# A change to a kernel

A Trainium2 kernel in raw Bass. Each change is traced through the code before it is run; then its result is given, and at the end why.

## The inputs

From the reference program:

~~~python
kernel_name = 'mk_xattn_ffn_d2_seqx_r8_8b9961'
~~~

The reference program's inputs, by name, type and shape:

~~~text
x: float32 [32, 64, 512]
ctx_4096: float32 [32, 64, 512]
mask_1x1xSxS2_ff0: float32 [1, 1, 64, 64]
L0_xattn_Wq_w: float32 [512, 512]
L0_xattn_Wq_b: float32 [512]
L0_xattn_Wk_w: float32 [512, 512]
L0_xattn_Wk_b: float32 [512]
L0_xattn_fn_w: float32 [512]
L0_xattn_qn_w: float32 [512]
L0_xattn_kn_w: float32 [512]
L0_ffn_c1_w: float32 [16, 512]
L0_ffn_c2_w: float32 [1792, 16]
L0_ffn_w1: float32 [1792, 512]
L0_ffn_w2t: float32 [1792, 512]
L1_xattn_Wq: float32 [4096, 512]
L1_xattn_Wk: float32 [1024, 512]
L1_xattn_Wv: float32 [1024, 512]
L1_xattn_Wo: float32 [512, 4096]
L1_xattn_q_norm_w: float32 [128]
L1_xattn_k_norm_w: float32 [128]
L1_ffn_weight: float32 [512, 512]
L1_ffn_bias: float32 [512]
L1_ffn_centroids: float32 [64, 512]
L1_ffn_assignments: int32 [512]
~~~

## The kernel

This version passes the check below. Parts that the changes do not touch are left out, as marked.

~~~python
from contextlib import ExitStack
import numpy as np
import concourse.bass as bass
from concourse import mybir
F32 = mybir.dt.float32
F32R = mybir.dt.float32r
BF16 = mybir.dt.bfloat16
F16 = mybir.dt.float16
I32 = mybir.dt.int32
ALU = mybir.AluOpType
ACT = mybir.ActivationFunctionType
AX = mybir.AxisListType
P = 128
D = 512
KD = D // P
ROWS = 2048
S = 64
CHUNK = 512
TPC = CHUNK // P
NCH = ROWS // CHUNK
NT = ROWS // P
INTER = 1792
NI = INTER // P
QC = 448
NQ = INTER // QC
# ... lines 26 to 30 left out
KVH = 8
HD = 128
G = H // KVH
# ... lines 34 to 54 left out
def split_mm(pe, out, a_hi, a_lo, b_hi, b_lo, first, last):
    pe.matmul(out, a_hi, b_hi, start=first, stop=False)
    pe.matmul(out, a_lo, b_hi, start=False, stop=False)
    return pe.matmul(out, a_hi, b_lo, start=False, stop=last)
class Prep:
    def __init__(self, nc, ctx, mem):
        self.m = mem
        sem = lambda n: ctx.enter_context(nc.semaphore(n))
# ... lines 63 to 67 left out
    def dve_stats(self, dve, p, cn, tiles=range(TPC), up=ACT_UP, combine=True):
        m = self.m
        for t in tiles:
            ins = dve.bn_stats(m.ln_st[:, t, :], m.x[:, bass.ts(cn * TPC + t, D)])
# ... lines 72 to 76 left out
    def dve_combine(self, dve, p, up=ACT_UP):
# ... lines 78 to 85 left out
        dve.tensor_scalar(m.ln_ve[:, :], m.ln_mv[:, :, 1], LN_EPS, up ** -2, ALU.add, ALU.mult).then_inc(self.var, 1)
# ... lines 87 to 92 left out
    def act_norm(self, act, p, cn, tiles=range(TPC)):
# ... lines 94 to 97 left out
        for t in tiles:
            ins = act.activation(m.xln[:, t, :], m.x[:, bass.ts(cn * TPC + t, D)], ACT.Identity, bias=m.ln_sh[:, t:t + 1],
# ... lines 100 to 109 left out
    def act_hi(self, act, p, banks, xT_hi, ks=range(KD)):
        for k in ks:
            act.wait_ge(self.ps, self.turn(p) * KD + k + 1)
            act.copy(xT_hi[:, k, :], banks[k][:, :]).then_inc(self.hi, 1)
    def dve_lo(self, dve, p, banks, xT_hi, xT_lo, ks=range(KD)):
        for k in ks:
            dve.wait_ge(self.hi, self.turn(p) * KD + k + 1)
            dve.tensor_tensor(xT_lo[:, k, :], banks[k][:, :], xT_hi[:, k, :], ALU.subtract).then_inc(self.lo, 1)
# ... lines 118 to 121 left out
def persistent(nc, ctx):
# ... lines 123 to 125 left out
    m.xT_hi, m.xT_lo = sb("xT_hi", [P, KD, CHUNK], F16), sb("xT_lo", [P, KD, CHUNK], F16)
# ... lines 127 to 141 left out
    m.wqh_ok, m.wql_ok, m.wkvh_ok, m.wkvl_ok, m.s_cTh, m.s_cTl = (
        ctx.enter_context(nc.semaphore(n)) for n in ("l1_wq_hi_ok", "l1_wq_ok", "l1_wkv_hi_ok", "l1_wkv_ok", "l1_cT_hi_ok",
# ... lines 144 to 150 left out
    m.cT0_hi, m.cT0_lo, m.wq_hi, m.wq_lo, m.wkv_hi, m.wkv_lo, m.wo_hi, m.wo_lo = (
        m.w16[:, e - h:e].rearrange("p (k f) -> p k f", k=KD) for h, e in zip(halves, ends))
    m.bank = [ctx.enter_context(nc.psum_tensor(f"bank{i}", [P, 512], F32)) for i in range(8)]
    return m
def l0_attention(nc, ctx, big_ctx, m, prep, fw, a):
# ... lines 156 to 161 left out
    bq_bank, bk_bank, bxT, b_prep, bqT, bkT, b_s, b_att = m.bank
# ... lines 163 to 191 left out
    NP, PW = 7, NI * D // 7
# ... lines 193 to 200 left out
    xT_hi, cT_hi, qT_hi, kT_hi = (xT4_hi[:, :, n * P:(n + 1) * P] for n in range(4))
    xT_lo, cT_lo, qT_lo, kT_lo = (xT4_lo[:, :, n * P:(n + 1) * P] for n in range(4))
# ... lines 203 to 218 left out
    s_s, s_nmx, s_p, s_rden = sem("s_ps"), sem("scores_max_steps"), sem("prob_ok"), sem("rden_ok")
# ... lines 220 to 239 left out
    blk = lambda bank: bank[:, :].rearrange("p (k s) -> p k s", k=KD)
# ... lines 241 to 251 left out
    def sp_steps(sp):
        def load_x(n):
            if n:
                sp.wait_ge(x_in, n * 16)
            sp.dma_start(m.x[:, bass.ts(n, D)], x_rows[n]).then_inc(x_in, 16)
# ... lines 257 to 260 left out
        def load_c(n):
            if n:
                sp.wait_ge(c_in_, n * 16)
            sp.dma_start(craw[:, bass.ts(n % 2, D)], c_rows[n]).then_inc(c_in_, 16)
        halves = [slice(0, 2), slice(2, 4)]
        load_cT(0)
        for e, ks in enumerate(halves):
            sp.dma_start(w_raw[1][:, ks, :], a.l0_wk[:, ks, :]).then_inc(wk_in[e], 16)
        load_x(0)
        for e, ks in enumerate(halves):
# ... lines 271 to 283 left out
        for n in range(2, NT):
# ... lines 285 to 300 left out
            if n - 1 in MAX2_AT:
# ... lines 302 to 304 left out
                sp.dma_start(w2_raw[e % 2], a.w2[:, bass.ts(e, PW)]).then_inc(w2_in[e % 2], 16)
    def pool_steps(pool):
# ... lines 307 to 316 left out
        def weigh(n):
# ... lines 318 to 322 left out
            pool.tensor_tensor(cw[:, :], craw[:, bass.ts(n % 2, D)], fnw, ALU.mult).then_inc(s_cw, 1)
        roots = iter(range(1, 4 * NT + 1))
        def root(out, mean, down, eps, done):
            pool.tensor_scalar(out, mean, down, eps, ALU.mult, ALU.add).then_inc(s_rve, 1)
# ... lines 327 to 336 left out
        def tile_roots(n):
# ... lines 338 to 343 left out
            pool.tensor_tensor(three, sums[:, 1:4], eps3[:, :], ALU.add).then_inc(s_rve, 1)
# ... lines 345 to 351 left out
        def features_lo(n):
            pool.wait_ge(s_f, n + 1)
            pool.tensor_tensor(f_lo[:, bass.ts(n % F_RING, D)], cw[:, :], f_hi[:, bass.ts(n % F_RING, D)],
# ... lines 355 to 391 left out
        def split_w1(s):
            cols = bass.ts(s, W1P // 2)
            pool.wait_ge(w1h_ok, s + 1)
            pool.tensor_tensor(fw.w1_lo[:, cols], w1_piece(s), fw.w1_hi[:, cols], ALU.subtract).then_inc(w1l_ok, 1)
# ... lines 396 to 411 left out
        def split_c2(half):
            cols = bass.ts(half, INTER // 2)
# ... lines 414 to 419 left out
            pool.tensor_tensor(fw.c2st[64:96, cols], fw.c2_raw[64:96, cols], fw.c2st[64:96, cols], ALU.subtract)\
# ... lines 421 to 423 left out
    def act_steps(act, before_exps):
        def squares_c(n):
# ... lines 426 to 432 left out
            act.activation(sq, craw[:, bass.ts(n % 2, D)], ACT.Square, scale=MEAN, accum_out=css(n)).then_inc(s_css, 1)
        def normalise(n):
# ... lines 435 to 440 left out
            act.activation(xn[:, :], m.x[:, bass.ts(n, D)], ACT.Identity, bias=sh(n), scale=rs(n)).then_inc(s_xn, 1)
        def features(n):
# ... lines 443 to 445 left out
            act.copy(f_hi[:, bass.ts(n % F_RING, D)], cw[:, :]).then_inc(s_f, 1)
        def rows_T(n):
            act.wait_ge(s_xT, n + 1)
            act.copy(xT_hi[:, :, :], blk(bxT)).then_inc(s_xTh, 1)
# ... lines 450 to 484 left out
        def split_w1(s):
            act.wait_ge(s_w1s, s + 2)
            act.copy(fw.w1_hi[:, bass.ts(s, W1P // 2)], w1_piece(s)).then_inc(w1h_ok, 1)
        def first_rows(n):
            t = NORM_AT[n]
            act.wait_ge(prep.shift, 1)
            act.activation(m.xln[:, t, :], m.x[:, bass.ts(t, D)], ACT.Identity, bias=m.ln_sh[:, t:t + 1],
# ... lines 492 to 511 left out
        def body(n, first=False, ahead=True, project=True):
# ... lines 513 to 542 left out
            if n in PREP_AT:
                t = PREP_AT[n]
                act.wait_ge(prep.ps, t + 1)
                act.copy(m.xT_hi[:, :, t * P:(t + 1) * P], blk(b_prep)).then_inc(prep.hi, 1)
# ... lines 547 to 583 left out
    def dve_steps(dve, before_last):
        def statistics(n):
# ... lines 586 to 588 left out
            dve.bn_stats(st[:, :], m.x[:, bass.ts(n, D)]).then_inc(s_ve, 1)
# ... lines 590 to 593 left out
        def rows_T(n):
            dve.wait_ge(s_xTh, n + 1)
            dve.tensor_tensor(xT_lo[:, :, :], blk(bxT), xT_hi[:, :, :], ALU.subtract).then_inc(s_xTl, 1)
        def key_bias(n):
            dve.wait_ge(s_k, n + 1)
            wait_features_root(dve, n)
            dve.scalar_tensor_tensor(kb[:, :], bk_bank[:, :], crs(n), bk, ALU.mult, ALU.add).then_inc(s_kb, 1)
        def query_bias(n):
            dve.wait_ge(s_q, n + 1)
            dve.tensor_tensor(qb[:, :], bq_bank[:, :], bq, ALU.add).then_inc(s_qb, 1)
# ... lines 604 to 612 left out
        def attended(n):
            dve.wait_ge(s_att, n + 1)
            dve.wait_ge(s_rden, n + 1)
            xt = m.x[:, bass.ts(n, D)]
            dve.scalar_tensor_tensor(xt, b_att[:, :], rden[:, :], xt, ALU.mult, ALU.add).then_inc(s_x, 1)
        def scores(n):
            dve.wait_ge(s_s, n + 1)
            dve.wait_ge(s_root, n + 1)
            dve.scalar_tensor_tensor(prob[:, :], b_s[:, 0:P], qrs(n), off[:, :], ALU.mult, ALU.add).then_inc(s_nmx, 1)
# ... lines 622 to 642 left out
        def body(n, first=False, ahead=True, project=True):
# ... lines 644 to 667 left out
            if n in PREP_AT:
                t = PREP_AT[n]
                cols = slice(t * P, (t + 1) * P)
                dve.wait_ge(prep.hi, t + 1)
                dve.tensor_tensor(m.xT_lo[:, :, cols], blk(b_prep), m.xT_hi[:, :, cols], ALU.subtract)\
# ... lines 673 to 696 left out
        def w1_scales():
# ... lines 698 to 703 left out
            dve.tensor_scalar(w1_pow[:, :].bitcast(I32), w1_top[:, :].bitcast(I32), EXP_BITS, None, ALU.bitwise_and)\
# ... lines 705 to 718 left out
        def w2_scales():
# ... lines 720 to 724 left out
            dve.tensor_scalar(w2_top[:, 0:1].bitcast(I32), w2_top[:, 1:2].bitcast(I32), EXP_BITS, None, ALU.bitwise_and)\
# ... lines 726 to 767 left out
    def pe_steps(pe, filler):
# ... lines 769 to 773 left out
        def project_k(n, first=False, ks=range(KD)):
            if 0 in ks:
                pe.wait_ge(s_cTl, n + 1)
            for k in ks:
                if first:
                    pe.wait_ge(wl_ok, k + 1)
                ins = split_mm(pe, bk_bank[:, :], cT_hi[:, k, :], cT_lo[:, k, :], w_hi[1][:, k, :], w_lo[1][:, k, :],
# ... lines 781 to 783 left out
        def project_q(n, first=False):
            pe.wait_ge(s_xTl, n + 1)
            for k in range(KD):
                if first:
                    pe.wait_ge(wl_ok, KD + k + 1)
                ins = split_mm(pe, bq_bank[:, :], xT_hi[:, k, :], xT_lo[:, k, :], w_hi[0][:, k, :], w_lo[0][:, k, :],
# ... lines 790 to 801 left out
        def attend(n):
# ... lines 803 to 805 left out
            row = bass.ts(n % F_RING, D)
            split_mm(pe, b_att[:, :], pT_hi[:, :], pT_lo[:, :], f_hi[:, row], f_lo[:, row], True, True).then_inc(s_att, 1)
        def body(n, first=False, ahead=True, project=True):
# ... lines 809 to 818 left out
            for k in range(KD):
                ins = split_mm(pe, b_s[:, 0:P], qT_hi[:, k, :], qT_lo[:, k, :], kT_hi[:, k, :], kT_lo[:, k, :],
                               k == 0, k == KD - 1)
            ins.then_inc(s_s, 1)
# ... lines 823 to 878 left out
    l0.sp, l0.pool, l0.act, l0.dve, l0.pe = sp_steps, pool_steps, act_steps, dve_steps, pe_steps
    l0.sems, l0.wide, l0.w2_raw, l0.w2_in, l0.w2_scale = a0_sems, wide, w2_raw, w2_in, w2_scale
    l0.s_w2m, l0.w2_maxima = s_w2m, NP
    l0.s_q, l0.s_s, l0.s_att, l0.s_x, l0.s_xTl, l0.s_qb, l0.s_kb = s_q, s_s, s_att, s_x, s_xTl, s_qb, s_kb
    l0.s_kTl, l0.s_pTl, l0.s_cw, l0.s_kn, l0.s_qss, l0.w1l_ok, l0.cl_ok = s_kTl, s_pTl, s_cw, s_kn, s_qss, w1l_ok, cl_ok
    return l0
def weight_scales(dve, m, n, cols):
    dve.wait_ge(m.s_ws, n * 5 + 1)
    dve.tensor_scalar(m.wtop[:, 0:cols], m.wtop[:, 0:cols], TINY, None, ALU.max).then_inc(m.s_ws, 1)
    dve.wait_ge(m.s_ws, n * 5 + 2)
    dve.tensor_scalar(m.wpow[:, 0:cols].bitcast(I32), m.wtop[:, 0:cols].bitcast(I32), EXP_BITS, None,
                      ALU.bitwise_and).then_inc(m.s_ws, 1)
    dve.wait_ge(m.s_ws, n * 5 + 3)
    dve.tensor_scalar(m.winv[:, 0:cols], m.wpow[:, 0:cols], 1.0 / TOP, None, ALU.mult).then_inc(m.s_ws, 1)
    dve.wait_ge(m.s_ws, n * 5 + 4)
    dve.reciprocal(m.wscale[:, 0:cols], m.winv[:, 0:cols]).then_inc(m.s_ws, 1)
# ... lines 895 to 906 left out
def stage_l0_attention_sparse_ffn(nc, m, prep, fw, r, a):
    with ExitStack() as ctx:
        sb = lambda n, s, d=F32: ctx.enter_context(nc.sbuf_tensor("f0_" + n, s, d))
        sem = lambda n: ctx.enter_context(nc.semaphore("f0_" + n))
# ... lines 911 to 913 left out
        bank = m.bank
        i_banks, h_banks, o_banks = bank[0:2], bank[2:5], bank[6:8]
        low_bank, first_low, wmax_bank = bank[5], bank[3], bank[6]
# ... lines 917 to 921 left out
        PW = NI * D // NP
# ... lines 923 to 934 left out
        desc_i, desc = small[:, 0:SPARSE].bitcast(I32), small[:, SPARSE:SPARSE + SPARSE // 2].bitcast(BF16)
# ... lines 936 to 955 left out
        quarter = lambda q: slice(q * QC, (q + 1) * QC)
        half_cols = lambda e: slice(e * NH * P, (e + 1) * NH * P)
        @block.sync
        def _(sp):
# ... lines 960 to 979 left out
            def rows_T(k, t):
                at, rows = k * TPC + t, slice(t * P, (t + 1) * P)
                to_hi, to_lo = (m.xT1_hi, m.xT1_lo) if k == 3 else (m.xT_hi, m.xT_lo)
# ... lines 983 to 987 left out
                sp.dma_start_transpose(to_hi[:, :, rows], xr_hi[:, t, :]).then_inc(s_xT, 16)
                sp.wait_ge(s_xrl, at + 1)
                sp.dma_start_transpose(to_lo[:, :, rows], xr_lo[:, t, :]).then_inc(s_xT, 16)
# ... lines 991 to 1022 left out
        def _(pool):
# ... lines 1024 to 1033 left out
            def split_w2(n):
                cols = slice(n * PW, (n + 1) * PW)
                pool.wait_ge(wh_ok, n + 1)
                pool.tensor_tensor(w2_lo[:, cols], raw[n], w2_hi[:, cols], ALU.subtract).then_inc(wl_ok, 1)
# ... lines 1038 to 1076 left out
        def _(act):
# ... lines 1078 to 1090 left out
            def low_hi(n):
                act.wait_ge(s_low, low_turn(n))
                act.activation(low[:, bass.ts(n % TPC, P)], low_bank[0:RK3, 0:P], ACT.Copy, scale=LOW_DOWN).then_inc(s_lowh, 1)
# ... lines 1094 to 1134 left out
            for h_ in range(2):
                cols = slice(h_ * HD, (h_ + 1) * HD)
                ins = act.activation(m.wkv_hi[:, :, cols], r.kv[:, :, cols], ACT.Copy, scale=m.wscale[:, 1 + h_:2 + h_])
# ... lines 1138 to 1142 left out
        def _(dve):
# ... lines 1144 to 1167 left out
            def add_out(n):
                dve.wait_ge(s_og, 2 * (n + 1))
                xt = m.x[:, bass.ts(n, D)]
                dve.scalar_tensor_tensor(xt, o_banks[n % 2][:, :], fw.w_out[:, :], xt, ALU.mult, ALU.add).then_inc(s_x, 1)
            def low_lo(n, cols, from_bank):
                dve.wait_ge(s_lowh, low_turn(n))
                dve.scalar_tensor_tensor(low[32:64, cols], from_bank, LOW_DOWN, low[32:64, cols], ALU.mult,
                                         ALU.subtract).then_inc(s_lowl, 1)
            l0.dve(dve, lambda: low_lo(0, slice(0, CHUNK), first_low[32:64, :]))
            def largest_half(col, half, part):
                dve.tensor_reduce(m.wpart[:, col + half:col + half + 1], part.rearrange("p k f -> p (k f)")[:, bass.ts(half, KD * D // 2)],
# ... lines 1179 to 1224 left out
            for n in range(NT):
# ... lines 1226 to 1228 left out
                if TPC <= n + 1 < NT:
                    low_lo(n + 1, bass.ts((n + 1) % TPC, P), low_bank[32:64, 0:P])
# ... lines 1231 to 1248 left out
            for h_ in range(2):
                cols = slice(h_ * HD, (h_ + 1) * HD)
                ins = dve.scalar_tensor_tensor(m.wkv_lo[:, :, cols], r.kv[:, :, cols], m.wscale[:, 1 + h_:2 + h_],
                                               m.wkv_hi[:, :, cols], ALU.mult, ALU.subtract)
# ... lines 1253 to 1263 left out
        def _(pe):
            def block_scores(n, q):
# ... lines 1266 to 1269 left out
                pe.matmul(i_banks[q % 2][:, 0:QC], low[:, bass.ts(n % TPC, P)], c2st[:, quarter(q)], start=True,
                          stop=True).then_inc(s_i, 1)
            def hidden(n, q):
                e, rows = n * NQ + q, bass.ts(n % TPC, P)
# ... lines 1274 to 1279 left out
                for k in range(KD):
                    ins = split_mm(pe, h_bank(e)[:, 0:QC], m.xT_hi[:, k, rows], m.xT_lo[:, k, rows],
                                   w1_hi[:, k, quarter(q)], w1_lo[:, k, quarter(q)], k == 0, k == KD - 1)
                ins.then_inc(s_h, 1)
            def low_rank(n):
                rows = bass.ts(n % TPC, P)
# ... lines 1286 to 1288 left out
                for k in range(KD):
                    ins = split_mm(pe, low_bank[0:RK3, 0:P], c1_hi[:, k, :], c1_lo[:, k, :], m.xT_hi[:, k, rows],
                                   m.xT_lo[:, k, rows], k == 0, k == KD - 1)
                ins.then_inc(s_low, 1)
            def out_half(n, e):
# ... lines 1294 to 1296 left out
                for j in range(e * NH, (e + 1) * NH):
                    cols = slice(j * D, (j + 1) * D)
                    ins = split_mm(pe, o_banks[n % 2][:, :], hT_hi[:, j, :], hT_lo[:, j, :], w2_hi[:, cols], w2_lo[:, cols],
                                   j == 0, j == NI - 1)
                ins.then_inc(s_og, 1)
            def first_out_half(e):
                pe.wait_ge(s_hT[e], 32)
                pe.wait_ge(wh_ok, (4, NP)[e])
                for j in range(e * NH, (e + 1) * NH):
                    cols = slice(j * D, (j + 1) * D)
                    pe.matmul(o_banks[0][:, :], hT_hi[:, j, :], w2_hi[:, cols], start=j == 0, stop=False)
                    pe.matmul(o_banks[0][:, :], hT_lo[:, j, :], w2_hi[:, cols], start=False, stop=False)
# ... lines 1309 to 1312 left out
            def weight_max_T(part):
# ... lines 1314 to 1318 left out
                for e, w in enumerate(range(4) if part == 0 else range(4, 8)):
                    ins = pe.transpose(wmax_bank[:, e * P:(e + 1) * P], m.wmax_b[:, w, :], m.ident[:, :])
                ins.then_inc(m.s_wmT, 1)
            def while_softmax(pe, part):
                if part < 2:
# ... lines 1324 to 1326 left out
                    for k in range(part * KD // 2, (part + 1) * KD // 2):
                        ins = split_mm(pe, first_low[0:RK3, :], c1_hi[:, k, :], c1_lo[:, k, :], m.xT_hi[:, k, :],
                                       m.xT_lo[:, k, :], k == 0, k == KD - 1)
# ... lines 1330 to 1391 left out
def stage_l1_attention_gated_ffn(nc, m, prep, r, a, done_sems):
    p0 = NCH
    with ExitStack() as ctx:
        sb = lambda n, s, d=F32: ctx.enter_context(nc.sbuf_tensor("a1_" + n, s, d))
        sem = lambda n: ctx.enter_context(nc.semaphore("a1_" + n))
        bank = m.bank
# ... lines 1398 to 1403 left out
        xT_hi = [m.xT_hi, m.xT1_hi] + [sb(f"xT_hi{c}", [P, KD, CHUNK], F16) for c in range(2, NCH)]
        xT_lo = [m.xT_lo, m.xT1_lo] + [sb(f"xT_lo{c}", [P, KD, CHUNK], F16) for c in range(2, NCH)]
# ... lines 1406 to 1443 left out
        s_s, s_sc, s_mk, s_nm, s_e, s_rden, s_p = (sem("s_ps"), sem("scores_ok"), sem("masked_ok"), sem("max_ok"),
# ... lines 1445 to 1452 left out
        gw_hi, gw_lo = gw_split[:, 0, :, :], gw_split[:, 1, :, :]
# ... lines 1454 to 1456 left out
        assign_i = part_of(kv_raw, D, 2 * D)[0:NCL, :].bitcast(I32)
# ... lines 1458 to 1462 left out
        z = [(cT_hi, cT_lo)[n % TPC // 2][n // TPC].rearrange("p k f -> p (k f)").bitcast(F32)[:, bass.ts(n % 2, D)]
             for n in range(NT)]
        gsb = lambda n, s, d=F32: ctx.enter_context(nc.sbuf_tensor("f1_" + n, s, d))
        gsem = lambda n: ctx.enter_context(nc.semaphore("f1_" + n))
        gmax, gmax_b = gsb("wmax", [P, 2]), m.wmax_b[:, 4:6, :]
        gtop, gpow, ginv, gscale = gsb("wtop", [P, 2]), gsb("wpow", [P, 2]), gsb("winv", [P, 2]), gsb("wscale", [P, 2])
        out_inv, logit_inv = gsb("out_inv", [P, 1]), gsb("logit_inv", [P, 1])
        gnm, gnm10, gden, grden = gsb("nmx", [P, NT]), gsb("nmx10", [P, NT]), gsb("den", [P, NT]), gsb("rden", [P, NT])
        row_sel, row_gain, ones_bf = gsb("row_sel", [P, NT]), gsb("row_gain", [P, NT]), gsb("ones_bf", [P, 1], BF16)
        cluster_id, cluster_f = gsb("cluster_id", [NCL, 1], I32), gsb("cluster_f", [NCL, 1])
        cl_sel, ones_cl = gsb("cl_sel", [NCL, P], BF16), gsb("ones_cl", [NCL, P])
        gmax_bank, cnt_bank, col_bank = bank[4], bank[4], bank[6]
        dense_banks = [bank[n] for n in (2, 0, 1, 2, 0, 2, 1, 0, 2, 1, 0, 7, 3, 2, 1, 0)]
        fourth_T = bank[5:8] + [bank[3]]
        bias_order = [5, 6, 7, 0, 1, 2, 3, 4, 10, 11, 8, 9, 12, 13, 14, 15]
        bias_first = (5, 6, 7, 10, 11, 12, 13, 14, 15)
        bias_at = {n: at + 1 for at, n in enumerate(bias_order)}
# ... lines 1480 to 1485 stand in the diff
        s_gm, s_gmT, gwh_ok, gwl_ok = gsem("weight_max_steps"), gsem("weight_max_ps"), gsem("w_hi_ok"), gsem("w_ok")
        const_ok, member_ok = gsem("const_steps"), gsem("member_steps")
        s_l, s_gnm, s_ge, s_hit = gsem("logits_ps"), gsem("max_steps"), gsem("exp_ok"), gsem("hit_steps")
        s_cnt, s_cl, s_col = gsem("count_ps"), gsem("cl_sel_ok"), gsem("col_ps")
        s_d, s_t, s_b, s_y, s_out = gsem("dense_ps"), gsem("scaled_ok"), gsem("bias_ok"), gsem("bias_rows_ok"), gsem("out_ok")
        s_rh, s_rl, s_rT = gsem("rows_hi_ok"), gsem("rows_lo_ok"), gsem("rowsT_in")
        rows_of = {0: 2, 1: 3, 2: 0, 3: 1, 4: 2}
        rows_ready = lambda k: 32 * TPC * (k + 1)
        tile_ready = lambda k, t: 32 * (TPC * k + t + 1)
        first_turned = 64
        queries_turned = lambda n: 64 * (n + 2)
        grow = lambda c: slice(c * TPC, (c + 1) * TPC)
        logits_of = lambda c: bank[(3, 3, 4, 5)[c]][:, 0:TPC * NCL].rearrange("p (t n) -> p t n", t=TPC)
        out_tiles = a.out.rearrange("(n p) d -> n p d", p=P)
        block = ctx.enter_context(nc.Block())
        s_banks, pv_banks, o_banks = bank[6:8], [bank[4:6], bank[6:8]], bank[0:2]
        q_banks = [bank[2], bank[3], bank[0], bank[1]]
# ... lines 1503 to 1505 left out
        holds = lambda i: 0 <= i < (KVH - 1) * NCH
        out_hi_done = lambda i: (i + 1) * (TPC + 1) + TPC
        kv_banks = [bank[2], bank[3]]
        prep_banks = [bank[2], bank[3], bank[0], bank[1]]
        wmax_bank, first_kv = bank[4][:, :].bitcast(BF16)[:, 0:4 * P], [bank[6], bank[7]]
        blocks = lambda ap: ap.rearrange("p (b s) -> p b s", s=S)
        by_scores = lambda ap, b: ap.rearrange("p (t r b) -> p t r b", t=TPC, r=2)[:, :, :, b]
        def run(eng, body):
            for c in range(NCH):
                body(c, 0, fresh=c < NCH - 1)
            for g in range(1, KVH - 1):
                for c in range(NCH):
                    body(c, g)
            for c in range(NCH - 1):
                body(c, KVH - 1, ahead=False)
        @block.sync
        def _(sp):
# ... lines 1523 to 1530 left out
            def queries_T(n, tiles=range(TPC)):
                t, top = slice(tiles.start, tiles.stop), tiles.stop - 1
                heads = slice(tiles.start * G, tiles.stop * G)
                if n:
                    sp.wait_ge(s_s, n * 2)
# ... lines 1536 to 1538 left out
                for b in range(2):
                    rows = slice(b * S, (b + 1) * S)
                    sp.dma_start_transpose(qT_hi[:, b, heads, :], qr_hi[rows, t, :].rearrange("p t f -> p (t f)")).then_inc(s_qT, 16)
                sp.wait_ge(s_ql, lo_done(n, top))
                for b in range(2):
                    rows = slice(b * S, (b + 1) * S)
                    sp.dma_start_transpose(qT_lo[:, b, heads, :], qr_lo[rows, t, :].rearrange("p t f -> p (t f)")).then_inc(s_qT, 16)
# ... lines 1546 to 1562 left out
                sp.dma_start(craw[c % 2][:, :, :], a.ctxT[c]).then_inc(c_in[c % 2], 16)
            def rows_T(k, tiles=range(TPC)):
                c = rows_of[k]
                for t in tiles:
                    rows = slice(t * P, (t + 1) * P)
                    sp.wait_ge(s_rh, k * TPC + t + 1)
                    sp.dma_start_transpose(xT_hi[c][:, :, rows], xr_hi[:, t, :]).then_inc(s_rT, 16)
                    sp.wait_ge(s_rl, k * TPC + t + 1)
                    sp.dma_start_transpose(xT_lo[c][:, :, rows], xr_lo[:, t, :]).then_inc(s_rT, 16)
            load_ctx(2)
            sp.wait_ge(prep.shift, p0 + 3)
            queries_T(0, range(0, 2))
            rows_T(0, range(0, 1))
            keys_T(0)
            queries_T(0, range(2, TPC))
            load_ctx(3)
# ... lines 1579 to 1584 stand in the diff
                        load_kv(g + 1)
                    if c == 1 and g + 1 < KVH:
                        load_o(g + 1)
                    if (g, c) == (KVH - 1, 0):
                        sp.wait_ge(wkvl_ok, KVH)
                        sp.dma_start(cent_raw, a.cent).then_inc(cent_in, 16)
                        sp.dma_start(assign_i, a.assign.partition_broadcast(NCL)).then_inc(const_in, 16)
                    if (g, c) == (KVH - 1, 2):
                        rows_T(2)
                    if (g, c) == (KVH - 1, 3):
                        rows_T(3)
                    if (g, c) == (0, 1):
                        sp.wait_ge(s_rT, rows_ready(0))
                        rows_T(1, range(0, 2))
                    i = g * NCH + c
                    probs_hi_T(i, 0)
# ... lines 1601 to 1606 left out
                    if g * NCH + c < last:
                        queries_T(g * NCH + c + 1)
                        keys_T(g * NCH + c + 1)
                    if (g, c) == (KVH - 1, 1):
                        sp.wait_ge(s_x, (KVH - 1) * NCH * TPC + 1)
                        sp.dma_start(bias, a.l1_b.partition_broadcast(P)).then_inc(const_in, 16)
                    if (g, c) == (0, 3):
                        sp.wait_ge(s_cTl, 4)
                        sp.dma_start(gw_raw[:, :, :], a.l1_w).then_inc(gw_in, 16)
                    if (g, c) == (0, 1):
                        sp.wait_ge(s_rT, tile_ready(1, 1))
                        rows_T(1, range(2, TPC))
                    if (g, c) == (0, 0):
                        sp.wait_ge(s_rT, tile_ready(0, 2))
                        sp.wait_ge(s_kT, 64)
                        rows_T(0, range(3, TPC))
# ... lines 1623 to 1632 stand in the diff
                pool.wait_ge(s_sc, i * 2 + u + 1)
                pool.tensor_tensor(blocks(prob[u][:, :]), blocks(prob[u][:, :]),
                                   mask[:, :].unsqueeze(1).broadcast_to([P, NB, S]), ALU.add).then_inc(s_mk, 1)
            def normalise(i, u):
                share = rden[:, u * NB:(u + 1) * NB].unsqueeze(2).broadcast_to([P, NB, S])
                pool.wait_ge(s_rden, (i * 2 + u) * 2 + 2)
                pool.tensor_tensor(blocks(p_hi[u][:, :]), blocks(prob[u][:, :]), share, ALU.mult).then_inc(s_ph, 1)
                pool.wait_ge(s_ph, i * 2 + u + 1)
                pool.tensor_tensor(blocks(prob[u][:, :]), blocks(prob[u][:, :]), share, ALU.mult).then_inc(s_p, 1)
            def key_roots(n):
                pool.wait_ge(s_kve, n + 1)
                pool.tensor_tensor(krs[:, :], kve[:, :], m.neg_half[:, 0:TPC], ALU.pow).then_inc(s_krs, 1)
            def query_roots(n, halves=range(2)):
                for u in halves:
                    half = slice(u * NB, (u + 1) * NB)
                    pool.wait_ge(s_qve, n + 2 if n else u + 1)
                    pool.tensor_tensor(qrs[:, half], qve[:, half], m.neg_half[:, half], ALU.pow).then_inc(s_qrs, 1)
# ... lines 1650 to 1654 left out
                    pool.tensor_tensor(xr_lo[:, t, :], m.xln[:, t, :], xr_hi[:, t, :], ALU.subtract).then_inc(s_rl, 1)
            def body(c, g, fresh=False, ahead=True):
                i = g * NCH + c
                add_mask(i, 0)
                if fresh and c == 0:
                    query_roots(0, range(1, 2))
                    rows_lo(0, range(2, 3))
                add_mask(i, 1)
                if fresh and c == 1:
                    rows_lo(1, range(0, 3))
                normalise(i, 0)
                if fresh and c == 0:
                    rows_lo(0, range(3, TPC))
                normalise(i, 1)
                if fresh and c == 1:
                    rows_lo(1, range(3, TPC))
# ... lines 1671 to 1678 stand in the diff
                if fresh and c == 0:
                    prep.pool_rstd(pool, p0 + 3)
                if not ahead and c >= 1:
                    rows_lo(c + 1)
            def add_bias(n):
                pool.wait_ge(s_y, bias_at[n])
                if n in bias_first:
                    pool.wait_ge(s_x, rows_added(n))
                    source = m.x[:, bass.ts(n, D)]
                else:
                    pool.wait_ge(s_t, n + 1)
                    source = z[n]
                pool.tensor_tensor(z[n], chosen_bias(n), source, ALU.add).then_inc(s_b, 1)
            def last_step():
                add_mask(last, 0)
# ... lines 1694 to 1710 left out
            query_roots(0, range(0, 1))
# ... lines 1712 to 1716 left out
        def _(act):
# ... lines 1718 to 1720 left out
            def split_kv(n):
                act.wait_ge(s_kv, n * NCH * 2)
                for h in range(2):
                    cols = slice(h * HD, (h + 1) * HD)
                    ins = act.activation(wkv_hi[:, :, cols], kv_raw[:, :, cols], ACT.Copy, scale=wscale[:, 1 + h:2 + h])
# ... lines 1726 to 1755 left out
            def keys(n):
                for h in range(2):
                    rows = slice(2 * h, 2 * h + 2)
                    act.wait_ge(s_kn, n * 2 + h + 1)
                    act.copy(kn_hi[:, h * 2 * P:(h + 1) * 2 * P], kn[:, rows, :].rearrange("p t f -> p (t f)")).then_inc(s_knh, 1)
# ... lines 1761 to 1766 left out
            def gated_exps(c):
# ... lines 1768 to 1770 left out
                for t in range(TPC):
                    col = slice(c * TPC + t, c * TPC + t + 1)
# ... lines 1773 to 1775 left out
            def split_gated():
                act.wait_ge(s_gm, 7)
                act.activation(cent_hi, cent_raw, ACT.Copy, scale=gscale[:, 1:2]).then_inc(gwh_ok, 1)
                act.activation(gw_hi, gw_raw[:, :, :], ACT.Copy, scale=gscale[:, 0:1]).then_inc(gwh_ok, 1)
# ... lines 1780 to 1789 left out
            def first_row_hi(t):
                xt = m.x[:, bass.ts(rows_of[0] * TPC + t, D)]
# ... lines 1792 to 1846 left out
            def bias_rows(n):
                act.wait_ge(s_hit, (n // TPC + 1) * 4 - 1)
                if n not in bias_first and n >= TPC:
                    act.wait_ge(s_b, bias_at[spare_of[n]])
                act.activation(chosen_bias(n), bias, ACT.Copy, scale=row_sel[:, n:n + 1]).then_inc(s_y, 1)
            def last_step():
# ... lines 1853 to 1865 left out
                prep.act_hi(act, pf + 3, fourth_T, xT_hi[3])
# ... lines 1867 to 1885 left out
        def _(dve):
            def weight_powers(n):
                dve.wait_ge(m.s_wm, n * 3 + 14)
                dve.tensor_scalar(wtop2[:, :].bitcast(I32), m.wmax[:, 0:4].bitcast(I32), EXP_BITS, None,
# ... lines 1890 to 1922 left out
            def split_kv(n):
                dve.wait_ge(wkvh_ok, n + 1)
                for h in range(2):
                    cols = slice(h * HD, (h + 1) * HD)
                    ins = dve.scalar_tensor_tensor(wkv_lo[:, :, cols], kv_raw[:, :, cols], wscale[:, 1 + h:2 + h],
                                                   wkv_hi[:, :, cols], ALU.mult, ALU.subtract)
# ... lines 1929 to 1933 left out
            def add_out(c, i, t, banks=o_banks):
                dve.wait_ge(s_o, i * TPC + t + 1)
                xt = m.x[:, bass.ts(c * TPC + t, D)]
                dve.scalar_tensor_tensor(xt, banks[t % 2][:, :], oinv[i // NCH % 2][:, c:c + 1], xt, ALU.mult,
                                         ALU.add).then_inc(s_x, 1)
# ... lines 1939 to 1942 left out
            def query_sums(n, tiles=range(TPC)):
                of = slice(tiles.start, tiles.stop)
# ... lines 1945 to 1947 left out
                for b in range(2):
                    for h in range(2):
                        rows = slice(b * S, (b + 1) * S)
                        ins = dve.tensor_scalar(by_scores(qve[h * S:(h + 1) * S, :], b)[:, of, :], qss[rows, h, of, :], qeps[rows, :],
                                                qgain[rows, :], ALU.add, ALU.mult)
# ... lines 1953 to 1958 left out
            def key_squares(c, n):
                dve.tensor_scalar(kve[:, :], kss[:, :], KEY_EPS / HD, keps[:, c:c + 1], ALU.mult, ALU.add).then_inc(s_kve, 1)
# ... lines 1961 to 1967 left out
            def keys_lo(n):
                for h in range(2):
                    rows = slice(h * 2 * P, (h + 1) * 2 * P)
                    dve.wait_ge(s_knh, n * 2 + h + 1)
                    dve.tensor_tensor(kn_lo[:, rows], kn[:, 2 * h:2 * h + 2, :].rearrange("p t f -> p (t f)"), kn_hi[:, rows],
                                      ALU.subtract).then_inc(s_knl, 1)
            def scores(i, u):
                dve.wait_ge(s_qrs, i * 2 + u + 1)
                dve.wait_ge(s_s, i * 2 + u + 1)
# ... lines 1977 to 1983 left out
            def denominators(i, u):
                dve.wait_ge(s_e, i * 2 + u + 1)
                half = slice(u * NB, (u + 1) * NB)
# ... lines 1987 to 1995 left out
            def outputs(i, u):
# ... lines 1997 to 1999 left out
                for b in range(2):
                    half = (slice(None), slice(u * NB, (u + 1) * NB), slice(b * S, (b + 1) * S))
# ... lines 2002 to 2013 left out
            def gated_scales():
# ... lines 2015 to 2020 left out
                dve.tensor_scalar(gpow[:, :].bitcast(I32), gtop[:, :].bitcast(I32), EXP_BITS, None, ALU.bitwise_and)\
# ... lines 2022 to 2031 left out
            def split_gated():
                dve.wait_ge(gwh_ok, 2)
                dve.scalar_tensor_tensor(gw_lo, gw_raw[:, :, :], gscale[:, 0:1], gw_hi, ALU.mult, ALU.subtract).then_inc(gwl_ok, 1)
            def gated_members():
                dve.wait_ge(const_in, 32)
                dve.wait_ge(const_ok, 2)
                dve.wait_ge(wol_ok, KVH)
# ... lines 2039 to 2042 left out
            def gated_stats(c, tiles=range(TPC)):
                dve.wait_ge(s_x, ((KVH - 1) * NCH + c) * TPC + tiles.stop + 1)
# ... lines 2045 to 2050 left out
            def gated_hits(c):
# ... lines 2052 to 2059 left out
                dve.wait_ge(s_hit, c * 4 + 2)
                dve.tensor_reduce(row_sel[:, grow(c)], hits[:, grow(c), :], AX.X, ALU.max).then_inc(s_hit, 1)
                dve.wait_ge(s_hit, c * 4 + 3)
                dve.tensor_scalar(row_gain[:, grow(c)], row_sel[:, grow(c)], out_inv[:, :], None, ALU.mult).then_inc(s_hit, 1)
            def scaled_rows(n):
                dve.wait_ge(s_d, n + 1)
                dve.wait_ge(s_hit, (n // TPC + 1) * 4)
                source = m.x[:, bass.ts(n, D)]
                if n in bias_first:
                    dve.wait_ge(s_b, bias_at[n])
                    source = z[n]
                dve.scalar_tensor_tensor(z[n], dense_banks[n][:, :], row_gain[:, n:n + 1], source, ALU.mult, ALU.add)\
                   .then_inc(s_t, 1)
            def chosen_columns(n):
                if n in bias_first:
                    dve.wait_ge(s_t, n + 1)
# ... lines 2076 to 2081 stand in the diff
                scores(i, 0)
                if first_step:
                    query(1, 0)
                    dve.wait_ge(prep.shift, p0 + 3)
                    prep.dve_stats(dve, p0 + 3, 3, range(0, 1))
                    largest(0, 0)
                    prep.dve_stats(dve, p0 + 3, 3, range(1, 3))
                scores(i, 1)
                if not first_step:
                    largest(i, 0)
                    largest(i, 1)
                if c == 0 and not fresh:
                    split_o(g)
                if ahead and c == 1 and not fresh:
                    largest_kv(dve, m, r, g + 1)
                if ahead and c == 2:
# ... lines 2098 to 2237 left out
            def last_step():
                c = NCH - 1
                add = lambda t: add_out(c, last, t, [bank[1], bank[0]])
# ... lines 2241 to 2246 left out
                scaled_rows(0)
                scaled_rows(1)
                denominators(last, 1)
                probs_lo(last, 0)
                scaled_rows(2)
                probs_lo(last, 1)
                gated_largest(1)
                scaled_rows(3)
# ... lines 2255 to 2257 left out
                scaled_rows(4)
                outputs(last, 1)
                for t in range(TPC - 1):
                    add(t)
                    gated_stats(c, range(t, t + 1))
                add(3)
                dve.wait_ge(prep.shift, pf + 3)
                gated_stats(c, range(3, TPC))
                scaled_rows(5)
                gated_members()
                scaled_rows(6)
                scaled_rows(7)
                gated_largest(2)
                prep.dve_lo(dve, pf + 3, fourth_T, xT_hi[3], xT_lo[3])
                gated_hits(2)
                scaled_rows(8)
# ... lines 2274 to 2294 stand in the diff
            dve.tensor_scalar(wqk[:, :], wqk[:, :], wscale[:, 8:9], 1 / (2 * TOP), ALU.mult, ALU.mult)
            dve.tensor_scalar(qgain[:, :], wscale[:, 8:9], wscale[:, 8:9], (KEY_UP / (2 * TOP)) ** 2, ALU.mult, ALU.mult)
            query_eps2(0)
            dve.memset(wsq[:, 3:4], 0.0).then_inc(s_gain, 1)
            prep.dve_stats(dve, p0 + 2, 2)
            chunk_factors()
            query(0, 0)
            split_ctx(1)
            query(0, 1)
            dve.wait_ge(s_gain, 3)
            query_sums(0, range(0, 2))
            values(0, 0, 0, first_kv)
            dve.wait_ge(s_kvact, 2)
            key_squares(0, 0)
            values(0, 1, 0, first_kv)
# ... lines 2310 to 2318 left out
        def _(pe):
# ... lines 2320 to 2326 left out
            def query_part(c, t, parts):
                rows = slice(t * P, (t + 1) * P)
                for k in parts:
                    ins = split_mm(pe, q_banks[t][:, :], xT_hi[c][:, k, rows], xT_lo[c][:, k, rows],
                                   wq_hi[:, k, :], wq_lo[:, k, :], k == 0, k == KD - 1)
                return ins
            def query_waits(n, t, weights=None, fresh=None, first=False):
                if t == 0 and weights is not None:
# ... lines 2335 to 2339 left out
                if fresh is not None:
                    pe.wait_ge(s_rT, tile_ready(fresh, max(t, 1) + 1 if fresh == 0 else t + 1))
            def keys_values(c, n, tiles, weights=None, banks=kv_banks):
                if 0 in tiles:
                    if weights is not None:
                        pe.wait_ge(wkvl_ok, weights + 1)
                for t in tiles:
                    if banks is kv_banks and t % 2 == 0:
                        pe.wait_ge(s_ql, lo_done(n, t // 2))
                    rows = slice(t * P, (t + 1) * P)
                    out = banks[t // 2][:, (t % 2) * 2 * HD:(t % 2 + 1) * 2 * HD]
                    for k in range(KD):
                        ins = split_mm(pe, out, cT_hi[c][:, k, rows], cT_lo[c][:, k, rows], wkv_hi[:, k, :], wkv_lo[:, k, :],
# ... lines 2353 to 2355 left out
            def scores(i, u):
# ... lines 2357 to 2362 left out
                for b in range(NB):
                    pair, t, e = (b // 2) % 2, 2 * u + b // 4, b % 2
                    heads, tb = slice(t * G + 2 * pair, t * G + 2 * pair + 2), 2 * t + e
                    ins = split_mm(pe, s_banks[u][:, b * S:(b + 1) * S], qT_hi[:, e, heads, :], qT_lo[:, e, heads, :],
                                   kT_hi[:, tb * S:(tb + 1) * S], kT_lo[:, tb * S:(tb + 1) * S], True, True)
                ins.then_inc(s_s, 1)
            def attend(i, u, e):
# ... lines 2370 to 2372 left out
                for t in range(2):
                    cols = slice(t * G * S, (t + 1) * G * S)
                    for n, (v, p) in enumerate(((v_hi[e], pT_hi), (v_lo[e], pT_hi), (v_hi[e], pT_lo))):
                        for b in range(2):
                            rows = slice(b * S, (b + 1) * S)
                            ins = pe.matmul(pv_banks[u][b][:, cols], v[rows, 2 * u + t, :], p[u][rows, cols],
                                            start=n == 0, stop=n == 2)
                ins.then_inc(s_pv, 1)
            def out_rows(i, t, weights=None, banks=o_banks, heads=range(G)):
# ... lines 2382 to 2387 left out
                if t == 0 and weights is not None:
# ... lines 2389 to 2393 left out
                e = i // NCH % 2
                for j in heads:
                    ins = split_mm(pe, banks[t % 2][:, :], oT_hi[:, t * G + j, :], oT_lo[:, t * G + j, :],
                                   wo_hi[e][:, j, :], wo_lo[e][:, j, :], j == 0, j == G - 1)
                if G - 1 in heads:
                    ins.then_inc(s_o, 1)
            def logits(c):
                if c < 3:
                    pe.wait_ge(s_rT, rows_ready(c + 2))
                else:
                    prep.wait_ready(pe, pf + c)
                if c == 0:
                    pe.wait_ge(gwl_ok, 2)
                for t in range(TPC):
                    rows = slice(t * P, (t + 1) * P)
                    for k in range(KD):
# ... lines 2410 to 2421 stand in the diff
                q_weights = kv_weights = g + 1 if cn == 0 else None
                o_weights = g if c == 0 else None
                ready = c - 1 if fresh and c else None
                first_step = fresh and c == 0
                if first_step:
                    query(1, 1, 0)
                scores(i, 0)
                if first_step:
                    query(1, 1, 1)
                    query_waits(1, 2)
                    query_part(1, 2, range(0, 2))
                scores(i, 1)
                if first_step:
                    query_part(1, 2, range(2, KD)).then_inc(s_q, 1)
                if not ahead and c == 1:
                    pe.wait_ge(s_gm, 2)
# ... lines 2438 to 2469 left out
            def last_step():
                e, turned = (NCH - 1) % 2, [bank[1], bank[0]]
                scores(last, 0)
                scores(last, 1)
                dense(0)
                pe.wait_ge(s_x, (last - 1) * TPC + 4)
                dense(1)
                pe.wait_ge(s_x, last * TPC + 1)
                dense(2)
                pe.wait_ge(s_ge, 1)
                logits(1)
                pe.wait_ge(s_t, 1)
                dense(3)
                pe.wait_ge(s_t, 2)
                dense(4)
                attend(last, 0, e)
                pe.wait_ge(s_t, 4)
                dense(5)
                attend(last, 1, e)
                out_rows(last, 0, banks=turned)
                pe.wait_ge(s_t, 5)
# ... lines 2491 to 2494 left out
                dense(6)
                pe.wait_ge(s_x, last * TPC + 5)
                dense(7)
                logits(2)
                pe.wait_ge(s_ge, 2)
                prep.pe_transpose(pe, pf + 3, fourth_T)
                pe.wait_ge(s_t, 6)
                dense(8)
                logits(3)
                pe.wait_ge(s_t, 7)
                dense(9)
                pe.wait_ge(s_t, 8)
                dense(10)
                pe.wait_ge(s_hit, NCH * 4 - 2)
                pe.wait_ge(const_ok, 3)
                pe.wait_ge(s_ge, 3)
# ... lines 2511 to 2524 stand in the diff
            keys_values(0, 0, range(TPC), 0, first_kv)
            query(0, 0, 2, 0, first=True)
            query(0, 0, 3, 0, first=True)
            run(pe, body)
            last_step()
def network(nc, a):
    with ExitStack() as ctx:
        m = persistent(nc, ctx)
        prep = Prep(nc, ctx, m)
        r = Mem()
        cut = [0, KD * G * HD, KD * (G + 2) * HD, KD * (G + 2) * HD + G * D, SHARED]
        r.q, r.kv, r.o, r.c = (m.shared[:, lo:hi].rearrange("p (k f) -> p k f", k=KD) for lo, hi in zip(cut, cut[1:]))
        with ExitStack() as early:
            fw = Mem()
            sb = lambda n, s, d=F32R: early.enter_context(nc.sbuf_tensor(n, s, d))
# ... lines 2540 to 2546 left out
def kernel(**inputs):
# ... lines 2548 to 2553 left out
    wk = given["L1_xattn_Wk"].T.reshape(D, KVH, HD)
    wv = given["L1_xattn_Wv"].T.reshape(D, KVH, HD)
    laid = {
# ... lines 2557 to 2573 left out
        "l1_wq": blocks(given["L1_xattn_Wq"].T.reshape(D, KVH, G * HD).swapaxes(0, 1), KVH),
        "l1_wkv": blocks(np.concatenate([wk, wv], axis=2).swapaxes(0, 1), KVH),
        "l1_wo": blocks(given["L1_xattn_Wo"].T.reshape(KVH, G * HD, D), KVH),
# ... lines 2577 to 2593 left out
~~~

## The check

Each version is built for the chip and then run in the instruction-level simulator with its race detector on. The run must end, and the outputs must be finite and agree with the reference within bounds. A version can fail by a data race, a semaphore race, a deadlock, NaN or inf, wrong values, a read of memory that it has not written, or a refusal by the build. The simulator fills memory that was never written with NaN and refuses most reads of bytes that still belong to an earlier tile. The race detector takes semaphore waits and drains, with what follows from them, as order. Queue order serves between TensorE's matmuls and transposes, except in the row-tile case below; on another engine it does not order a compute instruction's write after an earlier compute instruction's read, whatever the distance. It also counts as data races, when nothing orders them, two engines on one PSUM bank and 32-partition quadrant, reads included; two matmuls from different row tiles of one tiling mode into one bank and quadrant; and two Pool instructions in which different Q7 cores both read or both write the same 16 partitions, the cores being counted from each operand's start partition. A wait on an engine's compute instruction covers its earlier compute instructions. Most reads of SBUF or PSUM bytes last written under another tensor's name are refused, padding included.

## Change 1, to the kernel above

~~~diff
--- before.py
+++ after.py
@@ -1480,6 +1480,7 @@
         spare = [w.rearrange("p k f -> p (k f)").bitcast(F32)[:, bass.ts(e, D)] for w in (wq_hi, wq_lo) for e in range(2)]
         spare_of = {0: 0, 1: 1, 2: 2, 3: 3, 4: 0, 8: 1, 9: 2}
         chosen_bias = lambda n: z[n] if n in bias_first else spare[spare_of[n]]
+        half_columns, half_banks = [slice(0, D // 2), slice(D // 2, D)], [bank[0], bank[4]]
         last = KVH * NCH - 1
         rows_added = lambda n: (last - NCH + 1) * TPC + n + 2
         gw_in, cent_in, const_in, out_in = gsem("w_in"), gsem("cent_in"), gsem("const_in"), gsem("out_written")
@@ -1579,6 +1580,8 @@
             rows_T(0, range(1, 3))
             for g in range(KVH):
                 for c in range(NCH):
+                    if (c == 3 and g + 2 < KVH) or (c == 0 and 0 < g < KVH - 1) or (c == 1 and g + 1 < KVH):
+                        sp.wait_ge(s_s, 2 * (g * NCH + c) + 1)
                     if c == 3 and g + 2 < KVH:
                         load_q(g + 2)
                     if c == 0 and 0 < g < KVH - 1:
@@ -1623,10 +1626,13 @@
                         load_q(1)
                         load_kv(1)
             rows_T(4)
-            for n in range(NT):
+            for n in range(NT - 1):
                 sp.wait_ge(s_out, n + 1)
                 sp.dma_start(out_tiles[n], m.x[:, bass.ts(n, D)]).then_inc(out_in, 16)
-            sp.wait_ge(out_in, 16 * NT)
+            for h, cols in enumerate(half_columns):
+                sp.wait_ge(s_out, NT + h)
+                sp.dma_start(out_tiles[NT - 1][:, cols], m.x[:, bass.ts(NT - 1, D)][:, cols]).then_inc(out_in, 16)
+            sp.wait_ge(out_in, 16 * (NT + 1))
         @block.gpsimd
         def _(pool):
             def add_mask(i, u):
@@ -1671,8 +1677,9 @@
                 if not ahead and c >= 1:
                     prep.pool_rstd(pool, pf + c - 1)
                 if holds(i - 1):
-                    query_roots(i + 1)
+                    query_roots(i + 1, range(0, 1))
                     key_roots(i + 1)
+                    query_roots(i + 1, range(1, 2))
                 else:
                     key_roots(i + 1)
                     query_roots(i + 1)
@@ -2076,6 +2083,15 @@
                 else:
                     dve.wait_ge(s_b, bias_at[n])
                 dve.copy_predicated(m.x[:, bass.ts(n, D)], col_bank[:, :].bitcast(I32), z[n]).then_inc(s_out, 1)
+            def scaled_half(h, cols):
+                dve.wait_ge(s_d, NT + h)
+                dve.wait_ge(s_b, bias_at[NT - 1])
+                dve.scalar_tensor_tensor(z[NT - 1][:, cols], half_banks[h][:, cols], row_gain[:, NT - 1:NT],
+                                         z[NT - 1][:, cols], ALU.mult, ALU.add).then_inc(s_t, 1)
+            def chosen_half(h, cols):
+                dve.wait_ge(s_t, NT + h)
+                dve.copy_predicated(m.x[:, bass.ts(NT - 1, D)][:, cols], col_bank[:, cols].bitcast(I32),
+                                    z[NT - 1][:, cols]).then_inc(s_out, 1)
             def body(c, g, fresh=False, ahead=True):
                 i = g * NCH + c
                 first_step = fresh and c == 0
@@ -2274,21 +2290,19 @@
                 gated_largest(3)
                 scaled_rows(9)
                 gated_hits(3)
-                scaled_rows(10)
                 dve.wait_ge(s_cnt, 1)
                 dve.tensor_scalar(cl_sel[:, :], ones_cl[:, :], cnt_bank[0:NCL, 0:1], None, ALU.is_le).then_inc(s_cl, 1)
+                scaled_rows(10)
                 dve.wait_ge(s_col, 1)
                 for n in range(3):
                     chosen_columns(n)
-                for n in range(11, NT):
+                for n in range(11, NT - 1):
                     scaled_rows(n)
-                    if n < NT - 1:
-                        chosen_columns(3 * (n - 10))
-                        chosen_columns(3 * (n - 10) + 1)
-                        if n < NT - 2:
-                            chosen_columns(3 * (n - 10) + 2)
-                for n in range(14, NT):
-                    chosen_columns(n)
+                    for later in range(3 * (n - 10), 3 * (n - 9)):
+                        chosen_columns(later)
+                for h, cols in enumerate(half_columns):
+                    scaled_half(h, cols)
+                    chosen_half(h, cols)
             dve.tensor_copy(ident16[:, :], m.ident[:, :])
             dve.memset(nmx[:, :], 0.0).then_inc(s_x, 1)
             query_eps(0)
@@ -2410,12 +2424,15 @@
                         ins = split_mm(pe, logits_of(c)[:, t, :], xT_hi[c][:, k, rows], xT_lo[c][:, k, rows],
                                        cent_hi[:, k, :], cent_lo[:, k, :], k == 0, k == KD - 1)
                 ins.then_inc(s_l, 1)
+            def dense_part(n, parts, cols=slice(0, D), bank_of=None):
+                c, rows = n // TPC, bass.ts(n % TPC, P)
+                into = dense_banks[n] if bank_of is None else bank_of
+                for k in parts:
+                    ins = split_mm(pe, into[:, cols], xT_hi[c][:, k, rows], xT_lo[c][:, k, rows],
+                                   gw_hi[:, k, cols], gw_lo[:, k, cols], k == 0, k == KD - 1)
+                return ins
             def dense(n):
-                c, rows = n // TPC, bass.ts(n % TPC, P)
-                for k in range(KD):
-                    ins = split_mm(pe, dense_banks[n][:, :], xT_hi[c][:, k, rows], xT_lo[c][:, k, rows],
-                                   gw_hi[:, k, :], gw_lo[:, k, :], k == 0, k == KD - 1)
-                ins.then_inc(s_d, 1)
+                dense_part(n, range(KD)).then_inc(s_d, 1)
             def body(c, g, fresh=False, ahead=True):
                 i = g * NCH + c
                 cn = (c + 1) % NCH
@@ -2511,14 +2528,18 @@
                 for n in range(NT):
                     ins = pe.matmul(cnt_bank[0:NCL, 0:1], hits[:, n, :], ones_bf[:, :], start=n == 0, stop=n == NT - 1)
                 ins.then_inc(s_cnt, 1)
-                dense(11)
+                dense_part(11, range(0, 2))
                 pe.wait_ge(s_cl, 1)
                 pe.wait_ge(member_ok, 2)
                 pe.matmul(col_bank[:, :], cl_sel[:, :], member, start=True, stop=True).then_inc(s_col, 1)
+                dense_part(11, range(2, KD)).then_inc(s_d, 1)
                 dense(12)
-                for n in range(13, NT):
+                for n in range(13, NT - 1):
                     pe.wait_ge(s_t, n - 4)
                     dense(n)
+                pe.wait_ge(s_t, NT - 5)
+                for cols, into in zip(half_columns, half_banks):
+                    dense_part(NT - 1, range(KD), cols, into).then_inc(s_d, 1)
             query(0, 0, 0, 0, first=True)
             query(0, 0, 1, 0, first=True)
             pe.wait_ge(s_cTl, 1)
~~~

### Trace

1. The hunks, in order.
 - `half_columns, half_banks`: column slices 0:256 and 256:512, paired with banks 0 and 4.
 - SP loop: a new wait on `s_s` at `2 * (g * NCH + c) + 1` ahead of `load_q`, `load_kv` and `load_o`.
 - SP tail: 15 whole output DMAs, then two half-column DMAs; the final wait becomes 16 * 17.
 - Pool body: `query_roots` half 0, `key_roots`, `query_roots` half 1, where `holds(i - 1)`.
 - DVE: new `scaled_half` and `chosen_half`, touching z[15], m.x tile 15, `col_bank` (bank 6), banks 0 and 4, `s_d`, `s_b`, `s_t`, `s_out`.
 - DVE `last_step`: `scaled_rows(10)` moves after the `cl_sel` write, and the tail loops are rewritten.
 - PE: `dense_part`; `dense` calls it.
 - PE tail: dense 11 is split around the `col_bank` matmul, and dense 15 becomes two halves.

2. SP wait. Could it wait on something SP issues later? With i = 4g + c, the value 2i+1 is met by `scores(i, 0)` on PE. Trips:
 - i=0: c==0 needs 0<g, so no wait.
 - i=1: c==1, value 3.
 - i=3: value 7.
 - i=4: value 9.
 - i=25 (g=6, c=1): value 51. i=27 (g=6, c=3) has g+2=8, so no wait.
 - g=7: all three conditions are false.

 `scores(i, 0)` needs qT and kT of step i. SP issued them at the end of trip i-1: `queries_T(g * NCH + c + 1)`, `keys_T(...)`. That `queries_T(n)` already waits `s_s >= 2n`, so the new value is one scores group further on.

3. What precedes `scores(i, 0)` on PE is body(i-1). Its probability transposes are issued in trip i-1. Weights:
 - The query and kv weights for g+1 are first used in body(4g+3) (`cn == 0`).
 - kv for g+1 is loaded at i=4g, gated by `scores(4g, 0)`, which follows only body(4g-1), a user of kv g.
 - q for g+2 is loaded at i=4g+3 and first used in body(4g+7).
 - o for g+1 is loaded at i=4g+1 and first used in body(4g+4).

 DVE asks for kv g+1 in body(4g+1) after its own `scores`, and the load was released at `scores(4g, 0)`. No cycle appears.

4. The wait at i=1 also delays `rows_T(1, range(0, 2))`. Who consumes it? In PE, `ready = c - 1` is 1 only in body(2), after `scores(1, 0)`. In body(1), `ready` is 0, the k=0 rows, whose last tile is issued in trip 0 by `rows_T(0, range(3, TPC))`. Pool writes the low rows of k=1 after `add_mask(1, 1)`, itself after scores. The ACT side lies partly in left-out lines; nothing printed makes ACT need k=1 transposed before `scores(1, 0)`. Closed on the printed lines.

5. Pool reorder. Could a wait on `s_krs` have covered the half-1 read of `qve`, and now fail to? The next overwrite of `qve` is in `query_sums(n+1)`, issued in DVE body(n) after `scores(n, 0)` and `scores(n, 1)`. The latter waits `s_qrs >= 2n + 2`, exactly the half-1 root of n. That orders the read directly.
 For the write of `qrs` half 1 for n+1 against DVE's read in `scores(n, 1)`: the pool wait on `s_qve` at (n+1)+2 is met by `query_sums(n+1)`, later on DVE than that read, and a wait on an engine's compute instruction covers its earlier compute instructions.

6. Could the reorder deadlock? `key_roots(i+1)` waits `s_kve >= i+2`. DVE needs the half-1 root first at `scores(i+1, 1)`, which also needs step i+1's scores and thus its keys. DVE produces `kve` before that. The else branch runs keys ahead of both halves. All these operands start at partition 0, so each Q7 core keeps its own 16 partitions.

7. `scaled_rows(10)` after `cl_sel`. Does the count path need `s_t` = 11? PE before the count: dense(10) after `s_t >= 8`, then `s_hit >= 14`, `const_ok >= 3`, `s_ge >= 3`. `gated_hits(3)` on DVE precedes the `s_cnt` wait. No `s_t` 11 is needed.
 The old `s_cl` wait covered the bank 0 read of row 10; the new one does not. The next writer of bank 0 is the first half of dense 15, after `pe.wait_ge(s_t, NT - 5)` = 11. `scaled_rows` 0..10 give exactly 11. Closed.

8. Bank reuse before 15: dense 11 takes bank 7, dense 12 bank 3, dense 13 bank 2 (waits 9, row 8 read), dense 14 bank 1 (waits 10, row 9 read). The earlier bank 3 and 7 users are `fourth_T`, whose DVE reads in `prep.dve_lo` precede `gated_hits(3)` and so `s_hit` 14. ACT's reads precede those through `prep.hi`.

9. Splitting dense 11: k=0,1 with start at k=0 in bank 7; `col_bank` in bank 6 with its own start; then k=2,3 with start False. The Trainium skill's PSUM page says that a starting matmul clears bits only over its own bank and written quadrants, so the partial sum in bank 7 survives. The `col_bank` matmul has only NCL rows, but no other matmul shares its bank. `s_d` becomes 12 only after k=3, since the first part's return value is not incremented.

10. Bank 4 for dense 15's second half. Its latest prior accesses by ACT and DVE:
 - `logits_of(2)`, read by ACT for chunk 2: `s_ge` is waited at 1 before bank 3 is reused by logits(1), at 2 before `fourth_T`, and at 3 before the count. So 3 means that chunk 2 is done, on all partitions.
 - DVE reads of logits and of `cnt_bank[0:NCL, 0:1]`: all at or before the `cl_sel` instruction, which raises `s_cl`; PE waits `s_cl >= 1`.
 
 The count covers only NCL partitions, but these waits order the engines whatever the quadrant. Half 0 is read by DVE in bank 0 while PE writes bank 4, so there is no collision.

11. Counts.
 - `s_d`: dense 0..14 give 15, the halves 16 and 17; `scaled_half` waits 16 and 17.
 - `s_t`: rows 0..14 give 15, the halves 16 and 17; `chosen_half` waits 16 and 17.
 - `s_out`: chosen 0..2, then n=11: 3,4,5; n=12: 6,7,8; n=13: 9,10,11; n=14: 12,13,14. That is 15 in order, then 16 and 17; SP waits n+1 up to 15, then 16 and 17.
 - `out_in`: 15 + 2 = 17 DMAs, 272 = 16 * 17.

12. `scaled_half` has no `s_hit` wait. Is `row_gain[:, 15:16]` ordered? `scaled_rows(12)` on the same engine waited `s_hit >= 16`, and the `gated_hits(3)` write is covered. z[15] is written by Pool `add_bias(15)`, with `s_b >= bias_at[15]` = 16 waited. That also orders Pool's read of m.x tile 15 before `chosen_half` writes it. `s_col` was waited before the loop.

13. Chosen order: `chosen_columns(14)` now precedes row 15; it waits `s_t >= 15`, given by `scaled_rows(14)` just before. Rows 8 and 9 wait `s_b` 11 and 12; their Pool sources wait `s_t` 9 and 10, long met.

14. SP's half-0 DMA reads columns 0:256 of tile 15 while DVE writes 256:512: disjoint bytes. Operands: `scaled_half` has one PSUM input and one SBUF tensor; `chosen_half` has a PSUM mask at a 1024-byte offset, viewed as 4-byte elements, with SBUF data. Matmul outputs are 256 fp32 columns, within one bank. All are legal.

15. Forecast: no fault is found. The riskiest new access is the write of bank 4 by the second half of dense 15; it is closed by `pe.wait_ge(s_cl, 1)` together with `pe.wait_ge(s_ge, 3)`. The residual risk lies in left-out lines around the SP wait and the root reorder. A pass is expected.

Verdict before the run: it passes the check (chance of passing: 88 in 100).

### Result

The version passed the check. It also gave the right result on a Trainium2 chip.

## Why change 1 passed

A near version failed with a data race:

~~~text
PsumBankConflict: PSUM bank conflict (core 0): DVE READ(bank0) and the earlier PE WRITE(bank0) both use PSUM bank 0, partitions 0-31, and nothing orders them: the earlier instruction is PE instruction #9944 and engine DVE is only synchronized with PE instructions through #9932.
Prior Instruction I-21241 :  PE Matmult out=[dt.float32@bank0_set+256:[[512, 128], [1, 256]]] in=[dt.float16@shared_set+3840:[[14336, 128], [1, 256]], dt.float16@a1_xT_hi3_set+1920:[[2048, 128], [1, 128]]] start_tensor_calc=False stop_tensor_calc=True tile_size=(128, 128) tile_position=(0, 0)  update:S[f1_dense_ps]++1
[cut]
~~~

From that version to this one:

~~~diff
--- before.py
+++ after.py
@@ -1481,5 +1481,5 @@
         spare_of = {0: 0, 1: 1, 2: 2, 3: 3, 4: 0, 8: 1, 9: 2}
         chosen_bias = lambda n: z[n] if n in bias_first else spare[spare_of[n]]
-        half_columns = [slice(0, D // 2), slice(D // 2, D)]
+        half_columns, half_banks = [slice(0, D // 2), slice(D // 2, D)], [bank[0], bank[4]]
         last = KVH * NCH - 1
         rows_added = lambda n: (last - NCH + 1) * TPC + n + 2
@@ -2086,5 +2086,6 @@
             def scaled_half(h, cols):
                 dve.wait_ge(s_d, NT + h)
-                dve.scalar_tensor_tensor(z[NT - 1][:, cols], dense_banks[NT - 1][:, cols], row_gain[:, NT - 1:NT],
+                dve.wait_ge(s_b, bias_at[NT - 1])
+                dve.scalar_tensor_tensor(z[NT - 1][:, cols], half_banks[h][:, cols], row_gain[:, NT - 1:NT],
                                          z[NT - 1][:, cols], ALU.mult, ALU.add).then_inc(s_t, 1)
             def chosen_half(h, cols):
@@ -2424,8 +2425,9 @@
                                        cent_hi[:, k, :], cent_lo[:, k, :], k == 0, k == KD - 1)
                 ins.then_inc(s_l, 1)
-            def dense_part(n, parts, cols=slice(0, D)):
+            def dense_part(n, parts, cols=slice(0, D), bank_of=None):
                 c, rows = n // TPC, bass.ts(n % TPC, P)
+                into = dense_banks[n] if bank_of is None else bank_of
                 for k in parts:
-                    ins = split_mm(pe, dense_banks[n][:, cols], xT_hi[c][:, k, rows], xT_lo[c][:, k, rows],
+                    ins = split_mm(pe, into[:, cols], xT_hi[c][:, k, rows], xT_lo[c][:, k, rows],
                                    gw_hi[:, k, cols], gw_lo[:, k, cols], k == 0, k == KD - 1)
                 return ins
@@ -2537,6 +2539,6 @@
                     dense(n)
                 pe.wait_ge(s_t, NT - 5)
-                for cols in half_columns:
-                    dense_part(NT - 1, range(KD), cols).then_inc(s_d, 1)
+                for cols, into in zip(half_columns, half_banks):
+                    dense_part(NT - 1, range(KD), cols, into).then_inc(s_d, 1)
             query(0, 0, 0, 0, first=True)
             query(0, 0, 1, 0, first=True)
~~~

Row 15 is now computed in two column halves, so that VectorE can start on the first while TensorE computes the second. `dense_part(NT - 1, range(KD), cols, into)` raises `s_d` to 16 and then 17, and `scaled_half(0)` starts at 16, with nothing to hold back the second half's matmuls. This is sound only because `half_banks` is `[bank[0], bank[4]]`.

The near version wrote both halves through `dense_banks[NT - 1]`, which is bank 0. Its message names a DVE read of bank 0 against PE instruction #9944, with DVE synchronized only through #9932. The gap of 12 is KD = 4 times the three matmuls of `split_mm`, one whole half. The output `bank0_set+256` with 256 columns is the second half. The columns are disjoint, but the rule goes by bank and 32-partition quadrant; the message applies it and the Trainium skill's PSUM page states it.

Bank 4 is free by then: `pe.wait_ge(s_ge, 3)` stands after logits(2), and `pe.wait_ge(s_cl, 1)` follows DVE's read of `cnt_bank`. Bank 0 is safe through `pe.wait_ge(s_t, NT - 5)`, value 11, which covers `scaled_rows(10)` after its move behind the `cl_sel` write. In the kernel before the change, row 15 was one `dense` with one `s_d` increment, so no matmul followed the read's wait.

The trace in hindsight. The forecast was right. Step 10 decided it: "Half 0 is read by DVE in bank 0 while PE writes bank 4, so there is no collision." Step 7 closed the other half with `s_t` 11. Step 9 is false where it says "no other matmul shares its bank": `s_banks`, `pv_banks` and `fourth_T` also contain bank 6. What matters for the accumulation is that none is open there at that point. The meaning of `s_ge` 3 and steps 3 to 6 rested partly on left-out lines; the pass settles those orders for the simulator. The near version also lacked the `s_b` wait of step 12; its message does not name that pair, so any fault from it was not shown.

To carry over. When one PSUM result is split so that VectorE reads one part while TensorE still writes the next, check that the parts lie in different banks or different 32-partition quadrants, since disjoint columns do not help. Then find the wait that frees each newly borrowed bank from its last reader.
